# A change to a kernel

A Trainium2 kernel in raw Bass. Each change is traced through the code before it is run; then its result is given, and at the end why.

## The inputs

From the reference program:

~~~python
kernel_name = 'mk_pixart_resid_d2_seqx_r2_3b6e33'
~~~

The reference program's inputs, by name, type and shape:

~~~text
x: float32 [4, 2048, 512]
ctx_1024: float32 [4, 77, 512]
condB_tau: float32 [4]
fside_BxS2_0: float32 [4, 77]
L0_xcond_Wq: float32 [512, 512]
L0_xcond_bq: float32 [512]
L0_xcond_Wk: float32 [512, 512]
L0_xcond_bk: float32 [512]
L0_xcond_Wv: float32 [512, 512]
L0_xcond_bv: float32 [512]
L0_xcond_Wo: float32 [512, 512]
L0_xcond_bo: float32 [512]
L0_ffn_Win: float32 [512, 64]
L0_ffn_bin_: float32 [64]
L0_ffn_W1: float32 [64, 16]
L0_ffn_b1: float32 [64, 16]
L0_ffn_W2: float32 [64, 16]
L0_ffn_b2: float32 [64]
L0_ffn_Wout: float32 [64, 512]
L0_ffn_bout: float32 [512]
L1_xcond_Wq: float32 [512, 512]
L1_xcond_bq: float32 [512]
L1_xcond_Wk: float32 [512, 512]
L1_xcond_bk: float32 [512]
L1_xcond_Wv: float32 [512, 512]
L1_xcond_bv: float32 [512]
L1_xcond_Wo: float32 [512, 512]
L1_xcond_bo: float32 [512]
L1_ffn_ln_w: float32 [512]
L1_ffn_ln_b: float32 [512]
L1_ffn_Wqkv: float32 [1536, 512]
L1_ffn_Wout_l: float32 [512, 512]
L1_ffn_rt_q: float32 [1, 512]
L1_ffn_rt_kv: float32 [1, 512]
L1_ffn_gamma: float32 [512]
L1_ffn_Wq: float32 [512, 512]
L1_ffn_Wkv: float32 [1024, 512]
L1_ffn_Wout_h: float32 [512, 512]
L1_ffn_null_kv: float32 [2, 8, 64]
L1_ffn_null_q: float32 [512]
~~~

## The kernel

This version passes the check below. Parts that the changes do not touch are left out, as marked.

~~~python
import math
from contextlib import ExitStack
import concourse.bass as bass
from concourse import mybir
ALU = mybir.AluOpType
ACT = mybir.ActivationFunctionType
X = mybir.AxisListType.X
F = mybir.dt.float32
I32 = mybir.dt.int32
R = mybir.dt.float32r
B, S, D = 4, 2048, 512
NK = 77
NQ, NKV = 256, 512
NT = B * S // 128
NB = NT // 4
# ... lines 16 to 29 left out
class Banks:
    def __init__(self, pool):
        self.pool, self.turn, self.at, self.item = list(pool), 0, {}, {}
    def take(self, item):
        bank = self.pool[self.turn % len(self.pool)]
        self.turn += 1
        before = self.item.get(bank)
        self.item[bank], self.at[item] = item, bank
        return bank, before
# ... lines 39 to 50 left out
def mid(ap, n):
# ... lines 52 to 129 stand in the diff
        for k in range(19):
# ... lines 131 to 134 left out
def walk_b(prep=nothing, wl=nothing, scores=nothing, softexp=nothing, ptrans=nothing, pv=nothing, otrans=nothing,
           wo=nothing, loadxy=nothing, rt=nothing, gath=nothing, loadh=nothing):
# ... lines 137 to 145 left out
    for n in range(NT + 2):
        cur, p1, p2 = n < NT, 1 <= n <= NT, n >= 2
# ... lines 148 to 213 left out
def build(nc, a, out):
    PE, V, A, G, SY = nc.tensor, nc.vector, nc.scalar, nc.gpsimd, nc.sync
    Once.base.clear()
    pe, ve, ac, gp, sy = (Once(e) for e in (PE, V, A, G, SY))
    with ExitStack() as top:
        def sems(names):
            return [top.enter_context(nc.semaphore(s)) for s in names.split()]
# ... lines 221 to 239 left out
        def mms(outp, pairs):
            for i, (l, r) in enumerate(pairs):
                m = PE.matmul(outp, l, r, start=(i == 0), stop=(i == len(pairs) - 1))
            return m
        def mms3(outp, parts, first=True, final=True):
            for i, (lh, ll, rh, rl) in enumerate(parts):
                PE.matmul(outp, lh, rh, start=(first and i == 0), stop=False)
                PE.matmul(outp, lh, rl, start=False, stop=False)
                m = PE.matmul(outp, ll, rh, start=False, stop=(final and i == len(parts) - 1))
            return m
        def turn4(bank, src):
            for c in range(4):
                m = PE.transpose(ps[:, bank, 128 * c:128 * c + 128], src[:, 128 * c:128 * c + 128], ident[:, :])
            return m
        def quad(bank):
# ... lines 255 to 261 stand in the diff
        mvx = sb("mvx", [128, NT, 2])
        rsx = sb("rsx", [128, NT])
        comb = sb("comb", [128, NT])
# ... lines 265 to 267 left out
        xn = sb("xn", [128, 4, D])
# ... lines 269 to 271 left out
        at = arena("arena_x", 8192)
        xT = [at(f"xT{i}", 4096 * i, [128, 2, 4, D], R) for i in (0, 1)]
# ... lines 274 to 280 left out
        sb = alloc(pa)
        st, mv = sb("st", [128, 2, 4, 6]), sb("mv", [128, 2, 4, 2])
        vepsl, nm_, rs = sb("vepsl", [128, 2, 4]), sb("nm_", [128, 2, 4]), sb("rs", [128, 2, 4])
        Wq = [sb(f"Wq{i}", [128, 4, D], R) for i in (0, 1)]
        Wo = [sb(f"Wo{i}", [128, 4, D], R) for i in (0, 1)]
        Win = [sb(f"Win{i}", [128, 4, 128], R) for i in (0, 1)]
# ... lines 287 to 321 stand in the diff
        st_x3 = sems("st_x30 st_x31 st_x32 st_x33")
        pe_kv, pe_bias, pe_q, pe_s, pe_pt, pe_pv, pe_wo, pe_win, pe_wout = sems(
            "pe_kv pe_bias pe_q pe_s pe_pt pe_pv pe_wo pe_win pe_wout")
        pe_xt = sems("pe_xt0 pe_xt1")
        v_init, v_kv, v_feed, v_wlo, v_kb = sems("v_init v_kv v_feed v_wlo v_kb")
        v_eps, v_xlo = sems("v_eps0 v_eps1"), sems("v_xlo0 v_xlo1")
        v_sadd, v_max, v_den, v_olo, v_x, v_vx, v_sc, v_comb, v_acc, v_xf, v_bl = sems(
            "v_sadd v_max v_den v_olo v_x v_vx v_sc v_comb v_acc v_xf v_bl")
        a_whi, a_q, a_exp, a_pt, a_ohi, a_st, a_relu, a_zx = sems("a_whi a_q a_exp a_pt a_ohi a_st a_relu a_zx")
        a_ln, a_xhi = sems("a_ln0 a_ln1"), sems("a_xhi0 a_xhi1")
        g_chain, g_sub, g_norm, g_rx, g_cf = sems("g_chain g_sub g_norm g_rx g_cf")
# ... lines 333 to 339 stand in the diff
                 "xT": lambda s, u, t: (v_xlo[s], 4 * u + t + 1),
                 "Q": lambda u, c: (a_q, 4 * u + c + 1),
                 "win": lambda u: (a_st, u + 1),
                 "wout": lambda u, t: (v_xf, 4 * u + t + 1),
                 "S": lambda n, g: (v_sadd, 4 * n + g + 1),
                 "PT": lambda n, g: (a_pt, 4 * n + g + 1),
                 "PV": lambda n: (v_olo, n + 1),
                 "Wo": lambda n: (v_x, n + 1),
# ... lines 348 to 365 stand in the diff
            return n // 16
        def tensor_a():
            def setkv(L, k):
# ... lines 369 to 374 left out
                else:
# ... lines 376 to 378 left out
                    mms(ps[0:NK, p, :], [(ctxT[:, i, o:o + NK], wv[:, i, :]) for i in range(4)]).then_inc(pe_kv, 1)
            def turn(s, u, t):
                p = take("xT", s, u, t)
# ... lines 382 to 412 stand in the diff
                pe.wait_ge(a_q, 4 * u + 4)
                pe.wait_ge(v_kb, 4 * (kvi(n) + 1))
                mms(ps[:, p, 0:308], [(QT[:, u % 2, g, 128 * t:128 * t + 128],
                                       KB[kvi(n) % 2][:, g, :])]).then_inc(pe_s, 1)
            def ptrans(n, g):
# ... lines 418 to 423 left out
            def pv(n, f):
# ... lines 425 to 433 left out
            def wo(n):
                p = take("Wo", n)
                pe.wait_ge(v_olo, n + 1)
                pe.wait_ge(v_wlo, WO[n // NT])
                mms3(ps[:, p, :], [(OTp[0][:, n % 2, c, :], OTp[1][:, n % 2, c, :], Wo[0][:, c, :], Wo[1][:, c, :])
                                   for c in range(4)]).then_inc(pe_wo, 1)
            def wbias(k):
# ... lines 441 to 448 left out
                elif k == 9:
                    p = take("wbo")
                    pe.wait_ge(g_cf, 4)
                    mms(ps[:, p, :], [(cF[:, 128 * i:128 * i + 128], raw[:, i, 2 * D:3 * D])
                                      for i in range(4)]).then_inc(pe_bias, 1)
            for k in range(8):
# ... lines 455 to 464 stand in the diff
                    ve.wait_ge(pe_kv, 8 * L + k + 1)
                    ve.wait_ge(v_init, 2)
                    p = bank("K", L, k)
# ... lines 468 to 470 left out
                    m.then_inc(v_kv, 1)
                else:
                    b = k - 4
# ... lines 474 to 480 stand in the diff
                else:
                    ve.wait_ge(*x_loaded(u))
# ... lines 483 to 489 stand in the diff
                m.then_inc(v_chain, vc.up())
# ... lines 491 to 493 left out
                V.tensor_scalar(vepsl[:, s, :], mv[:, s, :, 1], 1e-5, None, ALU.add).then_inc(v_eps[s], 1)
            def low(s, u, t):
                ve.wait_ge(a_xhi[s], 4 * u + t + 1)
# ... lines 497 to 533 stand in the diff
                L, b = divmod(i, 4)
                ve.wait_ge(v_init, 1)
                ve.wait_ge(v_kv, 8 * L + 4)
                ve.wait_ge(pe_s, 64 * (i - 1))
# ... lines 538 to 552 stand in the diff
                ve.wait_ge(v_init, 3)
# ... lines 554 to 561 left out
            def norm(n):
                ve.wait_ge(a_exp, n + 1)
                V.tensor_reduce(dn[:, n % 2, :], Sb[:, n % 3, :].rearrange("p (h k) -> p h k", h=16), X,
# ... lines 565 to 575 stand in the diff
                ve.wait_ge(pe_wo, n + 1)
                ve.wait_ge(g_bias[0], n + 1)
                V.tensor_tensor(x, ps[:, bank("Wo", n), :], x, ALU.add).then_inc(v_x, 1)
# ... lines 579 to 587 left out
            def route(n):
                m = n - NT
                ve.wait_ge(a_zx, m + 1)
# ... lines 591 to 597 stand in the diff
                    ve.wait_ge(g_rx, m + 1)
                    V.tensor_tensor(comb[:, q], rsx[:, q], rsx[:, q], ALU.mult).then_inc(v_chain, vc.up())
# ... lines 600 to 603 left out
            def wbias(k):
# ... lines 605 to 609 left out
                elif k == 9:
                    ve.wait_ge(pe_bias, 4)
                    ve.wait_ge(g_bias[0], 2 * NT)
                    V.tensor_copy(bo[:, :], ps[:, bank("wbo"), :]).then_inc(v_bl, 1)
            V.memset(KB[0][:, :, :], 0.0)
# ... lines 615 to 621 stand in the diff
                setkv(0, k)
            for k in range(4):
                ve.wait_ge(a_whi, k + 1)
# ... lines 625 to 631 left out
            for k in range(4):
                ve.wait_ge(a_whi, k + 5)
                V.tensor_tensor(Wo[1][:, k, :], QT[:, 1, k, :], Wo[0][:, k, :].bitcast(F),
                                ALU.subtract).then_inc(v_wlo, 1)
            for k in range(4):
# ... lines 637 to 644 stand in the diff
                if s:
                    ac.wait_ge(v_x, 4 * u + t + 1)
# ... lines 647 to 709 stand in the diff
                if f:
# ... lines 711 to 722 stand in the diff
            A.dma_start(wk, a["wk1"]).then_inc(ld_wk, 16)
            ac.wait_ge(pe_kv, 8)
            A.dma_start(wv, a["wv1"]).then_inc(ld_wv, 16)
            ac.wait_ge(ld_wq, 16)
            for k in range(4):
                A.copy(Wq[0][:, k, :], QT[:, 0, k, :]).then_inc(a_whi, 1)
# ... lines 729 to 741 stand in the diff
                G.tensor_tensor(nm_[:, s, :], nm_[:, s, :], rs[:, s, :], ALU.mult).then_inc(g_nm[s], 1)
            def bias(s, u, t):
                row = cF if s else bo
# ... lines 745 to 764 stand in the diff
                    gp.wait_ge(v_max, n + 1)
                    G.tensor_tensor(sv, sv, last(mx[:, n % 2, :], NK), ALU.subtract).then_inc(g_sub, 1)
            def norm(n):
                sv = Sb[:, n % 3, :].rearrange("p (h k) -> p h k", h=16)
                gp.wait_ge(v_den, n + 1)
                G.tensor_tensor(sv, sv, last(dn[:, n % 2, :], NK), ALU.mult).then_inc(g_norm, 1)
            def wo(n):
# ... lines 772 to 777 left out
            def route(n):
# ... lines 779 to 785 left out
            def wbias(k):
                if k == 0:
                    gp.wait_ge(g_bias[1], NT)
                    for i in range(4):
                        G.tensor_copy(cF[:, 128 * i:128 * i + 128],
# ... lines 791 to 797 stand in the diff
                    sy.wait_ge(v_kv, 8 * L + k + 1)
                    SY.dma_start(Vd[L, k - 4], stage[:, :]).then_inc(st_V, 16)
            def kv(i, part):
# ... lines 801 to 804 left out
                sy.wait_ge(st_V, 64 * (L + 1))
                sy.wait_ge(pe_pv, 32 * (i - 1))
# ... lines 807 to 851 stand in the diff
                if n >= NT:
                    m = n - NT
                    sy.wait_ge(v_x, n + 1)
                    sy.wait_ge(st_x3[m % 4], 16 * (m // 4))
                    SY.dma_start(X3d[128 * m:128 * m + 128, :], x_of(n // 4)[:, n % 4, :]).then_inc(st_x3[m % 4], 16)
            def raws():
                sy.wait_ge(pe_q, 8 * NB)
                sy.wait_ge(pe_win, NB)
                for k in range(4):
                    SY.dma_start(raw[:, k, :], a["wqkv"][:, k, :]).then_inc(ld_raw, 16)
# ... lines 862 to 864 left out
            SY.dma_start(hh[0:NK, 0, :], a["bv0"]).then_inc(ld_ctx, 16)
            SY.dma_start(hh[0:NK, 1, :], a["bv1"]).then_inc(ld_ctx, 16)
            block(0)
# ... lines 868 to 882 stand in the diff
        vector_a()
# ... lines 884 to 888 left out
        at = arena("arena_w", 12288)
# ... lines 890 to 893 left out
        XH = at("XH", 8192, [128, 8, D])
        sb = alloc(top)
# ... lines 896 to 901 stand in the diff
        On = sb("OnB", [128, 2, D])
# ... lines 903 to 913 left out
        rout = sb("route", [128, 4, 128])
# ... lines 915 to 922 left out
        ld_w2, ld_h = sems("ld_w2 ld_h")
# ... lines 924 to 982 left out
        def tensor_b():
# ... lines 984 to 1018 left out
            def ptrans(n, q):
                p = take_b("PT", n, q)
                pe.wait_ge(ba_exp, n + 1)
                turn4(p, Sw[:, n % 2, 512 * q:512 * q + 512]).then_inc(b_pt, 1)
            def pv(n, p):
# ... lines 1024 to 1036 left out
                turn4(p, On[:, n % 2, :]).then_inc(b_ot, 1)
            def wo(n, part):
# ... lines 1039 to 1045 stand in the diff
                if part:
                    m.then_inc(b_wo, 1)
            def rt(k):
# ... lines 1049 to 1058 left out
                    m.then_inc(b_rt, 1)
                elif k < BITS - 2:
# ... lines 1061 to 1066 stand in the diff
                    p = take_b("rt", ITERS + k - BITS - 1)
                    pe.wait_ge(bv_z, 3 + ITERS - 1 + k - BITS)
# ... lines 1069 to 1082 left out
        def vector_b():
            def ln(n):
                ve.wait_ge(ld_xl[n % 6], 16 * (n // 6 + 1))
                ve.wait_ge(b_xt, n - 2)
                V.tensor_scalar(xn[:, n % 3, :], XL[:, n % 6, :], mvx[:, n, 0:1], comb[:, n:n + 1],
                                ALU.subtract, ALU.mult).then_inc(bv_ln, 1)
# ... lines 1089 to 1097 left out
                    V.tensor_tensor(xU[1][:, :, q], quad(bank_b("xT", n)), xU[0][:, :, q].bitcast(F),
                                    ALU.subtract).then_inc(bv_xlo, 1)
# ... lines 1100 to 1114 left out
            def scores(n, p):
                which = 1 if n % 16 == 0 else 2 if n % 16 == 15 else 0
                s = n % 2
# ... lines 1118 to 1124 stand in the diff
                if p:
# ... lines 1126 to 1128 left out
            def pv(n, p):
# ... lines 1130 to 1136 left out
            def wo(n, part):
                if part:
                    x = XY[:, n % 3, :]
                    ve.wait_ge(b_wo, n + 1)
                    ve.wait_ge(ld_xy[n % 3], 16 * (n // 3 + 1))
                    V.tensor_tensor(x, ps[:, bank_b("Wo", n), :], x, ALU.add).then_inc(bv_y, 1)
            def rt(k):
# ... lines 1144 to 1336 left out
            def ptrans(n, q):
                ac.wait_ge(b_pt, 4 * n + q + 1)
                ac.wait_ge(b_pv, 2 * n)
                A.copy(PU[:, 4 * q:4 * q + 4, :], quad(bank_b("PT", n, q))).then_inc(ba_pt, 1)
# ... lines 1341 to 1344 left out
            def softexp(n):
                ac.wait_ge(bg_sub, n + 1)
                A.activation(Sw[:, n % 2, :], Sw[:, n % 2, :], ACT.Exp).then_inc(ba_exp, 1)
# ... lines 1348 to 1360 left out
        def gpsimd_b():
# ... lines 1362 to 1381 left out
            def scores(n, p):
                if p:
                    sv = Sw[:, n % 2, :].rearrange("p (h n) -> p h n", h=8)
                    gp.wait_ge(bv_max, n + 1)
                    G.tensor_tensor(sv, sv, last(mw[:, n % 2, :], 256), ALU.subtract).then_inc(bg_sub, 1)
            def wo(n, part):
# ... lines 1388 to 1394 stand in the diff
            walk_b(prep=prep, scores=scores, wo=wo, gath=gath_g)
        def sync_b():
# ... lines 1397 to 1399 left out
            def prep(i, k):
                if k < 4 and 4 * i + k + 6 < NT:
                    load_xl(4 * i + k + 6)
# ... lines 1403 to 1406 left out
            def wo(n, part):
                if part:
                    sy.wait_ge(bv_y, n + 1)
                    SY.dma_start(Yd[128 * n:128 * n + 128, :], XY[:, n % 3, :]).then_inc(st_y[n % 3], 16)
                    sy.wait_ge(bg_yo, n + 1)
                    SY.dma_start(out[128 * n:128 * n + 128, :], yo[:, n % 2, :]).then_inc(st_o[n % 2], 16)
            def rt(k):
# ... lines 1414 to 1430 left out
                load_xl(n)
# ... lines 1432 to 1437 stand in the diff
            for k in range(2):
                sy.wait_ge(st_o[k], 16 * (NT // 2))
# ... lines 1440 to 1448 left out
        sb = alloc(pc)
# ... lines 1450 to 1582 left out
                    V.tensor_tensor(xh[1][:, :, q], quad(bank_c("xT", x)), xh[0][:, :, q].bitcast(F),
                                    ALU.subtract).then_inc(cv_xlo, 1)
# ... lines 1585 to 1602 left out
                V.tensor_reduce(m0[:, s, h:h + 1], ps[:, bank_c("S", m), :], X, ALU.max).then_inc(v_chain, vc.up())
# ... lines 1604 to 1623 left out
                V.tensor_tensor(o2, ps[:, bank_c("PV", x), 0:260].rearrange("p (h e) -> p h e", e=65), o2,
                                ALU.add).then_inc(cv_on2, 1)
# ... lines 1626 to 1640 left out
                V.scalar_tensor_tensor(oh[:, g % 2, :], ps[:, bank_c("Wo", g), :], fg[:, b % 3, qt:qt + 1],
                                       yg[:, b % 3, qt, :], ALU.mult, ALU.add).then_inc(c_fin, 1)
# ... lines 1643 to 1679 left out
            def wout(g):
                ac.wait_ge(c_ot, g + 1)
                ac.wait_ge(c_wo, g - 1)
                A.copy(OTh[0][:, g % 2, :, :], quad(bank_c("OT", g))).then_inc(ca_ohi, 1)
# ... lines 1684 to 1692 left out
            def wout(g):
                gp.wait_ge(c_fin, g + 1)
                G.indirect_dma_start(out, bass.IndirectOffsetOnAxis(idx[:, g:g + 1], 0), oh[:, g % 2, :],
                                     None).then_inc(sc[g % 2], 16)
# ... lines 1697 to 1750 left out
    cols = np.zeros((128, 16), np.float32)
# ... lines 1752 to 1790 left out
~~~

## The check

Each version is built for the chip and then run in the instruction-level simulator with its race detector on. The run must end, and the outputs must be finite and agree with the reference within bounds. A version can fail by a data race, a semaphore race, a deadlock, NaN or inf, wrong values, a read of memory that it has not written, or a refusal by the build. The simulator fills memory that was never written with NaN and refuses most reads of bytes that still belong to an earlier tile.

## Change 1, to the kernel above

~~~diff
--- before.py
+++ after.py
@@ -52,78 +52,85 @@
     return ap.unsqueeze(1).broadcast_to([ap.shape[0], n, ap.shape[1]])
 def nothing(*_):
     pass
-PREP = (0, 2, 4, 6, 8, 10, 12, 15, 17, 19, 21)
-LATE = (12, 13, 14, 15, 16, 17, 18, 19, 20, 21, 22)
-FEED = (0, 1, 2, 3, 4, 5, 6, 7, 8, 9, 10, 11, 12, 13, 14, 15, 16)
-def slot_a(z, prep, feed, kv, setkv, loadx, loadx19, new_q, new_o, raws, wbias):
+PREP = {"stats": (0,), "aggr": (1,), "rstd": (2,), "ln": (4, 5, 7, 9), "bias": (5, 6, 8, 10), "turn": (6, 8, 10, 12),
+        "low": (7, 9, 11, 13), "q": (16, 18, 20, 22)}
+FEED = {"stats": (0,), "aggr": (1,), "rstd": (2,), "ln": (4, 5, 7, 9), "bias": (5, 6, 8, 10), "turn": (6, 8, 10, 12),
+        "low": (7, 9, 11, 13), "win": (15,), "relu": (17, 19, 21, 23), "accu": (18, 20, 22, 24), "wout": (26, 27, 28, 29)}
+def slot_a(z, step):
     p, s = divmod(z, 24)
     if p == 0 and s < 8:
-        setkv(1, s)
-    if p == 15 and s < 4:
-        new_q(s)
-    if p == 16 and s == 14:
-        new_o()
-    if s == 9:
-        loadx(p)
-    if p == 17 and s == 18:
-        loadx19()
+        step("setkv", 1, s)
+    if p == 15 and s < 8:
+        step(("whi", "wlo")[s % 2], s // 2)
+    if p == 16 and 14 <= s < 18:
+        step("whi", 4 + s - 14)
+    if p == 16 and 15 <= s < 19:
+        step("wlo", 4 + s - 15)
+    if s == 21:
+        step("loadx", p)
     if p == 31:
         if s == 6:
-            raws()
+            step("raws")
         if 12 <= s < 22:
-            wbias(s - 12)
+            step("wbias", s - 12)
     if p < 31:
         if (p + 1) % 4 == 0 and s in (0, 3):
-            kv((p + 1) // 4, s // 3)
-        at = LATE if p in (15, 16, 17) else PREP
-        if s in at:
-            prep(p + 1, at.index(s))
-    f, s = divmod(z - 39, 24)
-    if 0 <= f < NB and s in FEED:
-        feed(f, FEED.index(s))
-def walk_a(scores=nothing, softexp=nothing, norm=nothing, ptrans=nothing, pv=nothing, wo=nothing, route=nothing,
-           prep=nothing, feed=nothing, kv=nothing, setkv=nothing, loadx=nothing, loadx19=nothing, new_q=nothing,
-           new_o=nothing, raws=nothing, wbias=nothing):
-    side = (prep, feed, kv, setkv, loadx, loadx19, new_q, new_o, raws, wbias)
-    kv(0, 0)
-    kv(0, 1)
-    for k in range(11):
-        prep(0, k)
+            step("kv", (p + 1) // 4, s // 3)
+        for name, at in PREP.items():
+            if s in at:
+                step(name, 0, p + 1, at.index(s))
+    for f in ((z - 39) // 24 - 1, (z - 39) // 24):
+        for name, at in FEED.items():
+            if 0 <= f < NB and z - 39 - 24 * f in at:
+                step(name, 1, f, at.index(z - 39 - 24 * f))
+def walk_a(**do):
+    def step(name, *key):
+        do.get(name, nothing)(*key)
+    step("kv", 0, 0)
+    step("kv", 0, 1)
+    for z in range(24):
+        for name, at in PREP.items():
+            if z in at:
+                step(name, 0, 0, at.index(z))
     for n in range(2 * NT + 4):
         cur, p1, p2, p3 = n < 2 * NT, 1 <= n <= 2 * NT, 2 <= n < 2 * NT + 2, 3 <= n < 2 * NT + 3
-        if n - 4 >= NT:
-            route(n - 4)
         if cur:
-            scores(n, 0)
-            scores(n, 1)
+            step("scores", n, 0)
+            step("scores", n, 1)
         if p1:
-            norm(n - 1)
+            step("softexp", n - 1)
+        if p3:
+            step("olo", n - 3)
         if p2:
-            ptrans(n - 2, 0)
+            step("ptrans", n - 2, 0)
         if cur:
-            scores(n, 2)
+            step("scores", n, 2)
         if p2:
-            ptrans(n - 2, 1)
+            step("ptrans", n - 2, 1)
         if cur:
-            scores(n, 3)
-        slot_a(6 * n, *side)
+            step("scores", n, 3)
+        if p1:
+            step("norm", n - 1)
+        slot_a(6 * n, step)
         if p2:
-            ptrans(n - 2, 2)
-        slot_a(6 * n + 1, *side)
+            step("ptrans", n - 2, 2)
+        slot_a(6 * n + 1, step)
         if p2:
-            ptrans(n - 2, 3)
+            step("ptrans", n - 2, 3)
         if p3:
-            wo(n - 3)
-        slot_a(6 * n + 2, *side)
+            step("wo", n - 3)
+        slot_a(6 * n + 2, step)
+        if 0 <= n - 4 - NT:
+            step("zrow", n - 4)
         if p2:
-            pv(n - 2, 0)
-        slot_a(6 * n + 3, *side)
+            step("pv", n - 2, 0)
+        slot_a(6 * n + 3, step)
         if p2:
-            pv(n - 2, 1)
-        if cur:
-            softexp(n)
-        slot_a(6 * n + 4, *side)
-        slot_a(6 * n + 5, *side)
+            step("pv", n - 2, 1)
+        slot_a(6 * n + 4, step)
+        if 0 <= n - 4 - NT:
+            step("route", n - 4)
+        slot_a(6 * n + 5, step)
 def slot_b(z, prep, gath):
     p, s = divmod(z, 16)
     if p + 1 < NB:
@@ -255,7 +262,7 @@
             return ps[:, bank, :].rearrange("p (c n) -> p c n", c=4)
         sb = alloc(top)
         ps = top.enter_context(nc.psum_tensor("ps", [128, 8, 512], F))
-        ident, grp, tri = sb("ident", [128, 128]), sb("grp", [128, 128]), sb("tri", [128, 128])
+        ident = sb("ident", [128, 128])
         mhalf = sb("mhalf", [128, 8])
         cols = sb("cols", [128, 16])
         scol = sb("scol", [128, 2, NT])
@@ -287,35 +294,35 @@
         OTp = [sb(f"OTp{i}", [128, 2, 4, 128], R) for i in (0, 1)]
         bq = sb("bq", [128, 2, 4])
         cF = sb("cF", [128, D])
-        rt_ = sb("rt", [128, 2, D])
         KT = [sb(f"KT{L}", [128, 4, B * NK]) for L in (0, 1)]
+        rt_ = KT[0][:, :, :].rearrange("p c n -> p (c n)")[:, 0:2 * D].rearrange("p (r d) -> p r d", r=2)
         KB = [sb(f"KB{s}", [128, 4, 4 * NK]) for s in (0, 1)]
         VS = sb("VS", [NK, 2, D])
         Wout = sb("Wout", [128, D])
         fcol = sb("fcol", [128, 32])
         dlt = sb("dlt", [128, B, NK])
-        XB = sb("XB", [128, 4, 4, D])
+        XB = sb("XB", [128, 5, 4, D])
         QT = sb("QT", [128, 2, 4, D])
         Sb = sb("Sb", [128, 3, 16 * NK])
         PT = sb("PT", [NK, 16, 128])
+        stage = PT[:, 0:4, :].rearrange("p c n -> p (c n)")
         mx, dn = sb("mx", [128, 2, 16]), sb("dn", [128, 2, 16])
         sTa = sb("sTa", [128, 3 * D])
         sT, junk, acc = (sTa[:, i * D:i * D + D] for i in (0, 1, 2))
-        stage = sb("vstage", [NK, D])
         hh = sb("hh", [128, 2, D])
-        zx = sb("zx", [128, D])
+        zx = xn[:, 2, :]
         sx = sb("sx", [128, 6])
         vx, nmx = sb("vx", [128, NT]), sb("nmx", [128, NT])
         kc = sb("kc", [128, 16])
         tau = kc[:, 12:16]
         ctxT = sTa[:, 0:4 * B * NK].rearrange("p (k n) -> p k n", k=4)
         b2t = sTa[0:64, 4 * B * NK:4 * B * NK + 128]
-        wk, wv = XB[:, 2, :, :], XB[:, 3, :, :]
-        win4 = zx[:, :].rearrange("p (k m) -> p k m", k=4)
+        wk, wv, spare = XB[:, 3, :, :], XB[:, 4, :, :], XB[:, NB % 5, :, :]
+        win4 = xn[:, 3, :].rearrange("p (k m) -> p k m", k=4)
         xin = a["x"].rearrange("(n t p) d -> n p t d", t=4, p=128)
         X2 = X2d.rearrange("(n t p) d -> n p t d", t=4, p=128)
         ld_ctx, ld_small, ld_wk, ld_wv, ld_wq, ld_wo, ld_win = sems("ld_ctx ld_small ld_wk ld_wv ld_wq ld_wo ld_win")
-        ld_x = sems("ld_x0 ld_x1 ld_x2 ld_x3")
+        ld_x = sems("ld_x0 ld_x1 ld_x2 ld_x3 ld_x4")
         ld_VS = sems("ld_VS0 ld_VS1")
         st_V, = sems("st_V")
         st_x2 = sems("st_x20 st_x21")
@@ -333,7 +340,8 @@
         g_nm, g_bias = sems("g_nm0 g_nm1"), sems("g_bias0 g_bias1")
         gc = Chain(g_chain)
         WQ, WO, WIN = (4, 16), (8, 20), 12
-        banks = Banks(range(8))
+        front, back = Banks(range(5)), Banks((5, 6, 7))
+        pool_a = {"S": front, "PT": front, "PV": front, "Wo": front}
         freed = {"K": lambda L, c: (v_kv, 8 * L + c + 1),
                  "V": lambda L, b: (v_kv, 8 * L + b + 5),
                  "b2": lambda: (v_feed, 3),
@@ -348,18 +356,18 @@
                  "wb": lambda k: (v_bl, k + 1),
                  "wbo": lambda: (v_bl, 3)}
         def take(kind, *key):
-            bank, before = banks.take((kind, *key))
+            bank, before = pool_a.get(kind, back).take((kind, *key))
             if before:
                 pe.wait_ge(*freed[before[0]](*before[1:]))
             return bank
         def bank(kind, *key):
-            return banks.at[kind, *key]
+            return pool_a.get(kind, back).at[kind, *key]
         def ring(u):
             return u if u < NB else u + 1
         def x_of(u):
-            return XB[:, ring(u) % 4, :, :]
+            return XB[:, ring(u) % 5, :, :]
         def x_loaded(u):
-            return ld_x[ring(u) % 4], 16 * (ring(u) // 4 + 1)
+            return ld_x[ring(u) % 5], 16 * (ring(u) // 5 + 1)
         def batch(n):
             return n % NT // 16
         def kvi(n):
@@ -382,31 +390,23 @@
                 pe.wait_ge(a_ln[s], 4 * u + t + 1)
                 pe.wait_ge(ld_ident, 16)
                 turn4(p, xn[:, 2 * s + t % 2, :]).then_inc(pe_xt[s], 1)
-            def prep(u, k):
-                if 3 <= k < 7:
-                    turn(0, u, k - 3)
-                elif k >= 7:
-                    c = k - 7
-                    p = take("Q", u, c)
-                    pe.wait_ge(v_xlo[0], 4 * u + 4)
-                    pe.wait_ge(v_wlo, WQ[u // NB])
-                    q = slice(128 * c, 128 * c + 128)
-                    mms3(ps[:, p, :], [(Wq[0][:, i, q], Wq[1][:, i, q], xT[0][:, 0, i, :], xT[1][:, 0, i, :])
-                                       for i in range(4)]).then_inc(pe_q, 1)
-            def feed(u, k):
-                if 3 <= k < 7:
-                    turn(1, u, k - 3)
-                elif k == 7:
-                    p = take("win", u)
-                    pe.wait_ge(v_xlo[1], 4 * u + 4)
-                    pe.wait_ge(v_wlo, WIN)
-                    mms3(ps[:, p, :], [(Win[0][:, i, :], Win[1][:, i, :], xT[0][:, 1, i, :], xT[1][:, 1, i, :])
-                                       for i in range(4)]).then_inc(pe_win, 1)
-                elif k >= 13:
-                    t = k - 13
-                    p = take("wout", u, t)
-                    pe.wait_ge(v_acc, 8 * (u + 1))
-                    mms(ps[:, p, :], [(acc[:, 128 * t:128 * t + 128], Wout[:, :])]).then_inc(pe_wout, 1)
+            def q(s, u, c):
+                p = take("Q", u, c)
+                pe.wait_ge(v_xlo[0], 4 * u + 4)
+                pe.wait_ge(v_wlo, WQ[u // NB])
+                k = slice(128 * c, 128 * c + 128)
+                mms3(ps[:, p, :], [(Wq[0][:, i, k], Wq[1][:, i, k], xT[0][:, 0, i, :], xT[1][:, 0, i, :])
+                                   for i in range(4)]).then_inc(pe_q, 1)
+            def win(s, u, t):
+                p = take("win", u)
+                pe.wait_ge(v_xlo[1], 4 * u + 4)
+                pe.wait_ge(v_wlo, WIN)
+                mms3(ps[:, p, :], [(Win[0][:, i, :], Win[1][:, i, :], xT[0][:, 1, i, :], xT[1][:, 1, i, :])
+                                   for i in range(4)]).then_inc(pe_win, 1)
+            def wout(s, u, t):
+                p = take("wout", u, t)
+                pe.wait_ge(v_acc, 8 * (u + 1))
+                mms(ps[:, p, :], [(acc[:, 128 * t:128 * t + 128], Wout[:, :])]).then_inc(pe_wout, 1)
             def scores(n, g):
                 u, t = divmod(n, 4)
                 p = take("S", n, g)
@@ -455,10 +455,9 @@
                 setkv(0, k)
             p = take("b2")
             pe.wait_ge(v_feed, 2)
-            pe.wait_ge(ld_small, 176)
+            pe.wait_ge(ld_small, 144)
             mms(ps[:, p, :], [(b2t[:, :], Wout[0:64, :])]).then_inc(pe_bias, 1)
-            walk_a(scores=scores, ptrans=ptrans, pv=pv, wo=wo, prep=prep, feed=feed, setkv=setkv,
-                   wbias=wbias)
+            walk_a(scores=scores, ptrans=ptrans, pv=pv, wo=wo, turn=turn, q=q, win=win, wout=wout, setkv=setkv, wbias=wbias)
         def vector_a():
             def setkv(L, k):
                 if k < 4:
@@ -474,7 +473,7 @@
                     ve.wait_ge(pe_kv, 8 * L + k + 1)
                     ve.wait_ge(st_V, 16 * (4 * L + b))
                     V.tensor_tensor(stage[:, :], ps[0:NK, bank("V", L, b), :], hh[0:NK, L, :], ALU.add).then_inc(v_kv, 1)
-            def stats(s, u):
+            def stats(s, u, t):
                 xb = x_of(u)
                 if s:
                     ve.wait_ge(v_x, 4 * u + 4)
@@ -483,7 +482,7 @@
                 for t in range(4):
                     m = V.bn_stats(st[:, s, t, :], xb[:, t, :])
                 m.then_inc(v_chain, vc.up())
-            def aggr(s, u):
+            def aggr(s, u, t):
                 ve.wait_ge(v_chain, vc.n)
                 for t in range(4):
                     m = V.bn_aggr(mv[:, s, t, :], st[:, s, t, :])
@@ -497,37 +496,22 @@
                 q = slice(128 * t, 128 * t + 128)
                 V.tensor_tensor(xT[1][:, s, :, q], quad(bank("xT", s, u, t)), xT[0][:, s, :, q].bitcast(F),
                                 ALU.subtract).then_inc(v_xlo[s], 1)
-            def prep(u, k):
-                if k == 0:
-                    stats(0, u)
-                elif k == 1:
-                    aggr(0, u)
-                elif 3 <= k < 7:
-                    low(0, u, k - 3)
-            def feed(u, k):
-                if k == 0:
-                    stats(1, u)
-                elif k == 1:
-                    aggr(1, u)
-                elif 3 <= k < 7:
-                    low(1, u, k - 3)
-                elif 8 <= k < 13:
-                    for j in range(max(1, 2 * (k - 8) - 1), 2 * (k - 8) + 1):
-                        ve.wait_ge(a_relu, 8 * u + j)
-                        h = hh[:, (j - 1) % 2, :]
-                        if j == 1:
-                            ve.wait_ge(pe_wout, 4 * u)
-                            V.tensor_scalar(acc, h, fcol[:, 16:17], None, ALU.mult).then_inc(v_acc, 1)
-                        else:
-                            ve.wait_ge(v_acc, 8 * u + j - 1)
-                            V.scalar_tensor_tensor(acc, h, fcol[:, 15 + j:16 + j], acc,
-                                                   ALU.mult, ALU.add).then_inc(v_acc, 1)
-                elif k >= 13:
-                    t = k - 13
-                    ve.wait_ge(pe_wout, 4 * u + t + 1)
-                    ve.wait_ge(g_bias[1], 4 * u + t + 1)
-                    x = x_of(u)[:, t, :]
-                    V.tensor_tensor(x, ps[:, bank("wout", u, t), :], x, ALU.add).then_inc(v_xf, 1)
+            def accu(s, u, k):
+                for j in (2 * k + 1, 2 * k + 2):
+                    ve.wait_ge(a_relu, 8 * u + j)
+                    h = hh[:, (j - 1) % 2, :]
+                    if j == 1:
+                        ve.wait_ge(pe_wout, 4 * u)
+                        V.tensor_scalar(acc, h, fcol[:, 16:17], None, ALU.mult).then_inc(v_acc, 1)
+                    else:
+                        ve.wait_ge(v_acc, 8 * u + j - 1)
+                        V.scalar_tensor_tensor(acc, h, fcol[:, 15 + j:16 + j], acc,
+                                               ALU.mult, ALU.add).then_inc(v_acc, 1)
+            def wout(s, u, t):
+                ve.wait_ge(pe_wout, 4 * u + t + 1)
+                ve.wait_ge(g_bias[1], 4 * u + t + 1)
+                x = x_of(u)[:, t, :]
+                V.tensor_tensor(x, ps[:, bank("wout", u, t), :], x, ALU.add).then_inc(v_xf, 1)
             def kv(i, part):
                 if part:
                     return
@@ -538,15 +522,11 @@
                 for k in range(4):
                     V.tensor_copy(KB[i % 2][32 * k:32 * k + 32, :, NK * k:NK * k + NK],
                                   KT[L][32 * k:32 * k + 32, :, NK * b:NK * b + NK]).then_inc(v_kb, 1)
-            def new_q(k):
+            def wlo(k):
+                w = (Wq, Wo)[k // 4]
                 ve.wait_ge(a_whi, 13 + k)
-                V.tensor_tensor(Wq[1][:, k, :], XB[:, 0, k, :], Wq[0][:, k, :].bitcast(F),
+                V.tensor_tensor(w[1][:, k % 4, :], spare[:, k % 4, :], w[0][:, k % 4, :].bitcast(F),
                                 ALU.subtract).then_inc(v_wlo, 1)
-            def new_o():
-                for k in range(4):
-                    ve.wait_ge(a_whi, 17 + k)
-                    V.tensor_tensor(Wo[1][:, k, :], XB[:, 0, k, :], Wo[0][:, k, :].bitcast(F),
-                                    ALU.subtract).then_inc(v_wlo, 1)
             def scores(n, g):
                 ve.wait_ge(pe_s, 4 * n + g + 1)
                 ve.wait_ge(pe_pt, 4 * (n - 2))
@@ -565,11 +545,10 @@
                                 ALU.add).then_inc(v_chain, vc.up())
                 ve.wait_ge(v_chain, vc.n)
                 V.reciprocal(dn[:, n % 2, :], dn[:, n % 2, :]).then_inc(v_den, 1)
-            def pv(n, f):
-                if f:
-                    ve.wait_ge(a_ohi, n + 1)
-                    V.tensor_tensor(OTp[1][:, n % 2, :, :], quad(bank("PV", n)), OTp[0][:, n % 2, :, :].bitcast(F),
-                                    ALU.subtract).then_inc(v_olo, 1)
+            def olo(n):
+                ve.wait_ge(a_ohi, n + 1)
+                V.tensor_tensor(OTp[1][:, n % 2, :, :], quad(bank("PV", n)), OTp[0][:, n % 2, :, :].bitcast(F),
+                                ALU.subtract).then_inc(v_olo, 1)
             def wo(n):
                 u, t = divmod(n, 4)
                 x = x_of(u)[:, t, :]
@@ -591,7 +570,7 @@
                 ve.wait_ge(ld_win, 32)
                 for r in range(2):
                     ve.wait_ge(v_sc, 2 * m + r)
-                    V.tensor_tensor_reduce(junk[:, :], zx[:, :], rt_[:, r, :], 1.0, 0.0, ALU.mult, ALU.add,
+                    V.tensor_tensor_reduce(junk[:, :], zx, rt_[:, r, :], 1.0, 0.0, ALU.mult, ALU.add,
                                            scol[:, r, m:m + 1]).then_inc(v_sc, 1)
                 if m % 4 == 3:
                     q = slice(m - 3, m + 1)
@@ -615,7 +594,7 @@
             V.memset(KB[1][:, :, :], 0.0).then_inc(v_init, 1)
             ve.wait_ge(ld_ctx, 64)
             V.tensor_scalar(kc[:, 12:16], kc[:, 8:12], ISQ, None, ALU.mult).then_inc(v_init, 1)
-            ve.wait_ge(ld_small, 176)
+            ve.wait_ge(ld_small, 144)
             V.tensor_scalar(dlt[:, :, :], dlt[:, :, :], ISQ, None, ALU.mult).then_inc(v_init, 1)
             ve.wait_ge(v_init, 1)
             for k in range(8):
@@ -637,8 +616,8 @@
                 ve.wait_ge(a_whi, k + 9)
                 V.tensor_tensor(Win[1][:, k, :], win4[:, k, :], Win[0][:, k, :].bitcast(F),
                                 ALU.subtract).then_inc(v_wlo, 1)
-            walk_a(scores=scores, norm=norm, pv=pv, wo=wo, route=route, prep=prep, feed=feed, kv=kv, setkv=setkv,
-                   new_q=new_q, new_o=new_o, wbias=wbias)
+            walk_a(scores=scores, norm=norm, olo=olo, wo=wo, route=route, stats=stats, aggr=aggr, low=low, accu=accu,
+                   wout=wout, kv=kv, setkv=setkv, wlo=wlo, wbias=wbias)
         def scalar_a():
             def ln(s, u, t):
                 ac.wait_ge(g_nm[s], u + 1)
@@ -647,63 +626,52 @@
                 else:
                     ac.wait_ge(*x_loaded(u))
                 ac.wait_ge(pe_xt[s], 4 * u + t - 1)
+                if s:
+                    ac.wait_ge(v_wlo, WIN)
                 A.activation(xn[:, 2 * s + t % 2, :], x_of(u)[:, t, :], ACT.Identity, bias=nm_[:, s, t:t + 1],
                              scale=rs[:, s, t:t + 1]).then_inc(a_ln[s], 1)
             def turn(s, u, t):
-                if t < 3:
-                    ln(s, u, t + 1)
                 ac.wait_ge(pe_xt[s], 4 * u + t + 1)
                 if s:
                     ac.wait_ge(pe_win, u)
                 else:
                     ac.wait_ge(pe_q, 4 * u)
                 A.copy(xT[0][:, s, :, 128 * t:128 * t + 128], quad(bank("xT", s, u, t))).then_inc(a_xhi[s], 1)
-            def prep(u, k):
-                if k == 2:
-                    ln(0, u, 0)
-                elif 3 <= k < 7:
-                    turn(0, u, k - 3)
-                elif k >= 7:
-                    c = k - 7
-                    ac.wait_ge(pe_q, 4 * u + c + 1)
-                    ac.wait_ge(pe_s, 16 * (u - 1))
-                    ac.wait_ge(ld_small, 176)
-                    if u < 2:
-                        ac.wait_ge(v_wlo, WO[0])
-                    A.activation(QT[:, u % 2, c, :], ps[:, bank("Q", u, c), :], ACT.Identity,
-                                 bias=bq[:, u // NB, c:c + 1]).then_inc(a_q, 1)
-            def feed(u, k):
-                if k == 2:
-                    ln(1, u, 0)
-                elif 3 <= k < 7:
-                    turn(1, u, k - 3)
-                elif k == 7:
-                    ac.wait_ge(pe_win, u + 1)
-                    ac.wait_ge(pe_kv, 16)
-                    A.copy(sT, ps[:, bank("win", u), :]).then_inc(a_st, 1)
-                elif 8 <= k < 13:
-                    ac.wait_ge(a_st, u + 1)
-                    ac.wait_ge(v_feed, 2)
-                    ac.wait_ge(v_kv, 16)
-                    for j in range(max(0, 2 * (k - 8) - 1), min(2 * (k - 8) + 1, 8)):
-                        ac.wait_ge(v_acc, 8 * u + j - 1)
-                        A.activation(hh[:, j % 2, :], sT, ACT.Relu, bias=fcol[:, 8 + j:9 + j],
-                                     scale=fcol[:, j:j + 1]).then_inc(a_relu, 1)
-            def new_q(k):
-                ac.wait_ge(ld_x[0], 80)
-                ac.wait_ge(pe_q, 4 * NB)
-                A.copy(Wq[0][:, k, :], XB[:, 0, k, :]).then_inc(a_whi, 1)
-            def new_o():
-                ac.wait_ge(ld_wo, 32)
-                ac.wait_ge(pe_wo, NT)
-                for k in range(4):
-                    A.copy(Wo[0][:, k, :], XB[:, 0, k, :]).then_inc(a_whi, 1)
+            def q(s, u, c):
+                ac.wait_ge(pe_q, 4 * u + c + 1)
+                ac.wait_ge(pe_s, 16 * (u - 1))
+                ac.wait_ge(ld_small, 144)
+                if u < 2:
+                    ac.wait_ge(v_wlo, WO[0])
+                A.activation(QT[:, u % 2, c, :], ps[:, bank("Q", u, c), :], ACT.Identity,
+                             bias=bq[:, u // NB, c:c + 1]).then_inc(a_q, 1)
+            def win(s, u, t):
+                ac.wait_ge(pe_win, u + 1)
+                ac.wait_ge(pe_kv, 16)
+                A.copy(sT, ps[:, bank("win", u), :]).then_inc(a_st, 1)
+            def relu(s, u, k):
+                ac.wait_ge(a_st, u + 1)
+                ac.wait_ge(v_feed, 2)
+                ac.wait_ge(v_kv, 16)
+                for j in (2 * k, 2 * k + 1):
+                    ac.wait_ge(v_acc, 8 * u + j - 1)
+                    A.activation(hh[:, j % 2, :], sT, ACT.Relu, bias=fcol[:, 8 + j:9 + j],
+                                 scale=fcol[:, j:j + 1]).then_inc(a_relu, 1)
+            def whi(k):
+                if k < 4:
+                    ac.wait_ge(ld_x[NB % 5], 16 * (NB // 5 + 1))
+                    ac.wait_ge(pe_q, 4 * NB)
+                else:
+                    ac.wait_ge(ld_wo, 32)
+                    ac.wait_ge(pe_wo, NT)
+                A.copy((Wq, Wo)[k // 4][0][:, k % 4, :], spare[:, k % 4, :]).then_inc(a_whi, 1)
             def softexp(n):
                 ac.wait_ge(g_sub, n + 1)
                 A.activation(Sb[:, n % 3, :], Sb[:, n % 3, :], ACT.Exp).then_inc(a_exp, 1)
             def ptrans(n, g):
                 ac.wait_ge(pe_pt, 4 * n + g + 1)
                 ac.wait_ge(pe_pv, 2 * (n - 1) + g // 2 + 1)
+                ac.wait_ge(st_V, 128)
                 A.copy(PT[:, 4 * g:4 * g + 4, :],
                        ps[0:NK, bank("PT", n, g), :].rearrange("p (c n) -> p c n", c=4)).then_inc(a_pt, 1)
             def pv(n, f):
@@ -711,12 +679,14 @@
                     ac.wait_ge(pe_pv, 2 * n + 2)
                     ac.wait_ge(pe_wo, n - 1)
                     A.copy(OTp[0][:, n % 2, :, :], quad(bank("PV", n))).then_inc(a_ohi, 1)
-            def route(n):
+            def zrow(n):
                 m = n - NT
                 ac.wait_ge(g_rx, m + 1)
                 ac.wait_ge(v_sc, 2 * m)
-                A.activation(zx[:, :], x_of(n // 4)[:, n % 4, :], ACT.Identity, bias=nmx[:, m:m + 1],
+                ac.wait_ge(pe_xt[1], NT)
+                A.activation(zx, x_of(n // 4)[:, n % 4, :], ACT.Identity, bias=nmx[:, m:m + 1],
                              scale=rsx[:, m:m + 1]).then_inc(a_zx, 1)
+            A.preload_act_table_set("natural_log_exp_and_others")
             A.dma_start(wk, a["wk0"]).then_inc(ld_wk, 16)
             A.dma_start(wv, a["wv0"]).then_inc(ld_wv, 16)
             ac.wait_ge(pe_kv, 4)
@@ -729,13 +699,12 @@
             ac.wait_ge(ld_wo, 16)
             for k in range(4):
                 A.copy(Wo[0][:, k, :], QT[:, 1, k, :]).then_inc(a_whi, 1)
-            ac.wait_ge(ld_win, 32)
+            ac.wait_ge(ld_win, 16)
             for k in range(4):
                 A.copy(Win[0][:, k, :], win4[:, k, :]).then_inc(a_whi, 1)
-            walk_a(softexp=softexp, ptrans=ptrans, pv=pv, route=route, prep=prep, feed=feed, new_q=new_q,
-                   new_o=new_o)
+            walk_a(softexp=softexp, ptrans=ptrans, pv=pv, zrow=zrow, ln=ln, turn=turn, q=q, win=win, relu=relu, whi=whi)
         def gpsimd_a():
-            def aggr(s, u):
+            def rstd(s, u, t):
                 gp.wait_ge(v_eps[s], u + 1)
                 G.tensor_tensor(rs[:, s, :], vepsl[:, s, :], mhalf[:, 0:4], ALU.pow).then_inc(g_chain, gc.up())
                 gp.wait_ge(g_chain, gc.n)
@@ -745,20 +714,11 @@
                 if s:
                     gp.wait_ge(v_feed, 3)
                 else:
-                    gp.wait_ge(ld_small, 176)
+                    gp.wait_ge(ld_small, 144)
                     gp.wait_ge(ld_wq, 16 * (u // NB + 1))
                 gp.wait_ge(a_ln[s], 4 * u + t + 1)
                 x = x_of(u)[:, t, :]
                 G.tensor_tensor(x, x, row[:, :], ALU.add).then_inc(g_bias[s], 1)
-            def some(s, u, k):
-                if k == 1:
-                    aggr(s, u)
-                elif 2 <= k < 6:
-                    bias(s, u, k - 2)
-            def prep(u, k):
-                some(0, u, k)
-            def feed(u, k):
-                some(1, u, k)
             def scores(n, g):
                 if g == 3:
                     sv = Sb[:, n % 3, :].rearrange("p (h k) -> p h k", h=16)
@@ -791,7 +751,7 @@
                                       lnwb[:, 4 + i:5 + i].broadcast_to([128, 128])).then_inc(g_cf, 1)
             G.memset(mhalf[:, :], -0.5).then_inc(g_chain, gc.up())
             gp.wait_ge(g_chain, gc.n)
-            walk_a(scores=scores, norm=norm, wo=wo, route=route, prep=prep, feed=feed, wbias=wbias)
+            walk_a(scores=scores, norm=norm, wo=wo, route=route, rstd=rstd, bias=bias, wbias=wbias)
         def sync_a():
             def setkv(L, k):
                 if k >= 4:
@@ -807,45 +767,45 @@
                 SY.dma_start(VS[:, s, :], Vd[L, b]).then_inc(ld_VS[s], 16)
             def block(u):
                 if u < NB:
-                    SY.dma_start(x_of(u), xin[u]).then_inc(ld_x[ring(u) % 4], 16)
+                    SY.dma_start(x_of(u), xin[u]).then_inc(ld_x[ring(u) % 5], 16)
                 else:
                     sy.wait_ge(st_x2[u % 2], 16 * ((u - NB) // 2 + 1))
-                    SY.dma_start(x_of(u), X2[u - NB]).then_inc(ld_x[ring(u) % 4], 16)
+                    SY.dma_start(x_of(u), X2[u - NB]).then_inc(ld_x[ring(u) % 5], 16)
             def loadx(p):
                 if p == 0:
                     sy.wait_ge(pe_kv, 12)
-                    block(2)
+                    block(3)
                 elif p == 1:
                     sy.wait_ge(pe_kv, 16)
-                    block(3)
-                elif p < 14:
-                    sy.wait_ge(st_x2[p % 2], 16 * ((p - 2) // 2 + 1))
-                    block(p + 2)
-                elif p == 14:
-                    sy.wait_ge(st_x2[0], 16 * 7)
-                    SY.dma_start(XB[:, 0, :, :], a["wq1"]).then_inc(ld_x[0], 16)
+                    block(4)
                 elif p < 18:
                     sy.wait_ge(st_x2[p % 2], 16 * ((p - 2) // 2 + 1))
-                    block(p + 1)
-                elif p < 30:
+                    if p == 13:
+                        SY.dma_start(spare, a["wq1"]).then_inc(ld_x[NB % 5], 16)
+                    else:
+                        block(p + 3 if p < 13 else p + 2)
+                    if p == 12:
+                        sy.wait_ge(v_kb, 16)
+                        SY.dma_start(rt_, a["rt"]).then_inc(ld_win, 16)
+                    if p == 17:
+                        sy.wait_ge(v_wlo, WO[1])
+                        block(20)
+                elif p < 29:
                     done_x(p - 2)
-                    block(p + 2)
-            def loadx19():
-                sy.wait_ge(v_wlo, WO[1])
-                block(19)
+                    block(p + 3)
             def done_x(u):
                 sy.wait_ge(a_zx, 4 * (u - NB) + 4)
                 for t in range(4):
                     m = 4 * (u - NB) + t
                     sy.wait_ge(st_x3[t], 16 * (m // 4 + 1))
-            def new_q(k):
+            def wlo(k):
                 if k == 3:
                     sy.wait_ge(v_wlo, WQ[1])
-                    SY.dma_start(XB[:, 0, :, :], a["wo1"]).then_inc(ld_wo, 16)
+                    SY.dma_start(spare, a["wo1"]).then_inc(ld_wo, 16)
                     sy.wait_ge(g_bias[0], NT)
                     SY.dma_start(bo[:, :], a["bo1"]).then_inc(ld_wq, 16)
-            def feed(u, k):
-                if k == 16:
+            def wout(s, u, t):
+                if t == 3:
                     sy.wait_ge(v_xf, 4 * u + 4)
                     SY.dma_start(X2[u], x_of(u)).then_inc(st_x2[u % 2], 16)
             def wo(n):
@@ -868,15 +828,15 @@
             SY.dma_start(QT[:, 0, :, :], a["wq0"]).then_inc(ld_wq, 16)
             for dst, src in ((bq[:, :, :], "bq"), (fcol[:, :], "fcol"), (Wout[:, :], "wout"), (cF[:, :], "bout"),
                              (bo[:, :], "bo0"), (dlt[:, :, :], "delta"), (lnwb[:, :], "lnwb"), (gam[:, :], "gam"),
-                             (grp[:, :], "c_grp"), (tri[:, :], "c_tri"), (cols[:, :], "cols")):
+                             (cols[:, :], "cols")):
                 SY.dma_start(dst, a[src]).then_inc(ld_small, 16)
             SY.dma_start(QT[:, 1, :, :], a["wo0"]).then_inc(ld_wo, 16)
             block(1)
             SY.dma_start(win4, a["win"]).then_inc(ld_win, 16)
-            SY.dma_start(rt_[:, :, :], a["rt"]).then_inc(ld_win, 16)
+            block(2)
             for k in range(8):
                 setkv(0, k)
-            walk_a(wo=wo, feed=feed, kv=kv, setkv=setkv, loadx=loadx, loadx19=loadx19, new_q=new_q, raws=raws)
+            walk_a(wo=wo, wout=wout, kv=kv, setkv=setkv, loadx=loadx, wlo=wlo, raws=raws)
             for i in range(4):
                 sy.wait_ge(st_x3[i], 16 * NB)
         tensor_a()
@@ -896,6 +856,7 @@
         fg, ss = sb("fg", [128, 3, 6]), sb("ss", [128, 3, 8])
         sth, mvh, rsh = sb("sth", [128, 6, 6]), sb("mvh", [128, 6, 2]), sb("rsh", [128, 6])
         half = sb("half", [128, 8])
+        grp, tri = sb("grp", [128, 128]), sb("tri", [128, 128])
         pb = ExitStack()
         sb = alloc(pb)
         OT = sb("OT", [128, 2, 4, 128])
@@ -1039,7 +1000,7 @@
                 if part == 0:
                     take_b("Wo", n)
                     pe.wait_ge(ba_ot, n + 1)
-                    pe.wait_ge(ld_w2, 48)
+                    pe.wait_ge(ld_w2, 80)
                 p = bank_b("Wo", n)
                 for c in (2 * part, 2 * part + 1):
                     m = PE.matmul(ps[:, p, :], OT[:, n % 2, c, :], Wlo[:, c, :], start=(c == 0), stop=(c == 3))
@@ -1061,6 +1022,7 @@
                     it, part_ = lse(k)
                     if part_ == 2:
                         p = take_b("rt", it)
+                        pe.wait_ge(ld_w2, 80)
                         pe.wait_ge(ba_e, it)
                         PE.matmul(ps[:, p, 0:1], grp[:, :], part, start=True, stop=True).then_inc(b_rt, 1)
                 elif BITS < k < BITS + 31:
@@ -1118,7 +1080,7 @@
                 b0 = bank_b("S", n, p)
                 ve.wait_ge(b_s, 2 * n + p + 1)
                 ve.wait_ge(b_pt, 4 * (n - 1))
-                ve.wait_ge(ld_w2, 48)
+                ve.wait_ge(ld_w2, 80)
                 V.tensor_tensor(Sw[:, s, 1024 * p:1024 * p + 1024].rearrange("p (j n) -> p j n", j=4),
                                 ps[:, b0:b0 + 2, :].rearrange("p b (k n) -> p (b k) n", k=2),
                                 mid(msk[:, which, :], 4), ALU.add).then_inc(bv_sadd, 1)
@@ -1388,7 +1350,7 @@
                 if part:
                     gp.wait_ge(bv_y, n + 1)
                     gp.wait_ge(st_o[n % 2], 16 * (n // 2))
-                    gp.wait_ge(ld_w2, 48)
+                    gp.wait_ge(ld_w2, 80)
                     G.tensor_tensor(yo[:, n % 2, :], XY[:, n % 3, :], nulq[:, :], ALU.add).then_inc(bg_yo, 1)
             G.memset(half[:, :], 0.5)
             G.memset(VU[:, :, :, :], 1.0).then_inc(bg_one, 1)
@@ -1432,6 +1394,8 @@
             SY.dma_start(Wlo[:, :, :], a["wlo"]).then_inc(ld_w2, 16)
             SY.dma_start(msk[:, :, :], a["c_mask"]).then_inc(ld_w2, 16)
             SY.dma_start(nulq[:, :], a["nulq"]).then_inc(ld_w2, 16)
+            SY.dma_start(grp[:, :], a["c_grp"]).then_inc(ld_w2, 16)
+            SY.dma_start(tri[:, :], a["c_tri"]).then_inc(ld_w2, 16)
             walk_b(prep=prep, loadxy=loadxy, wo=wo, rt=rt, loadh=loadh)
             for k in range(3):
                 sy.wait_ge(st_y[k], 16 * ((NT - 1 - k) // 3 + 1))
~~~

### Trace

1. Hunks in order.
- Schedule: `slot_a`/`walk_a` become named steps with offset tables. `softexp(n-1)`, `olo(n-3)`, `zrow` and `route` get new positions.
- Memory: `grp`/`tri` leave phase A; `rt_` becomes a view of `KT[0]`; `XB` goes from 4 to 5 slots; `stage` becomes a view of `PT`; `zx` and `win4` become `xn[:, 2]` and `xn[:, 3]`; `wk`/`wv` take slots 3/4; `spare` is slot 1.
- PSUM: one pool of 8 banks becomes `front` (5) and `back` (3).
- Waits: `ld_small` 176→144, `ld_win` 32→16 for Win, `ld_w2` 48→80, and new waits on `st_V` 128, `pe_xt[1]` NT, `v_wlo` WIN and `v_kb` 16.
- ScalarE gains `preload_act_table_set`.
- Sync gets new `loadx`, `wlo` and load order. Phase B loads `grp`/`tri`.

2. DMA counts. The small list has bq, fcol, wout, cF, bo0, delta, lnwb, gam, cols: 9 × 16 = 144. `ld_w2` has wlo, msk, nulq, grp, tri: 80. `ld_win` has win (16), then rt at p=12 (32). ScalarE needs only win and waits 16; `route` still waits 32. All counts agree. Waits inside left-out lines cannot be seen.

3. Space. `XB` adds 4·512·4 = 8192 bytes. Removed in phase A: grp/tri 1024, rt 4096, stage 2048, zx 2048, so 9216. The total falls by 1024 bytes. Phase B receives the same 1024 that it held before.

4. Ring of five, `ring(u)=u` or `u+1`. `loadx(p)` is at z=24p+21, and the X2 store of u=p-2 is at 39+24(p-2)+29 = 24p+20, one slot earlier.
- p=2: waits u=0 stored, block(5), slot 0: right.
- p=12: waits u=10, block(15), slot 0: right.
- p=13: waits `st_x2[1]` 96 (u=11, slot 1), loads wq1 into slot 1. `ld_x[1]` then holds rings 1, 6, 11, 16 = 64, and `whi` waits 16·(3+1)=64.
- p=14: block(16), ring 17, slot 2, freed by u=12; `x_loaded` is 64, the fourth load.
- p=17: block(19), slot 0, freed by u=15 (128); then `v_wlo` 20 frees slot 1 for block(20), whose count is 80.
- p=18: `done_x(16)`, block(21), slot 2. p=28: `done_x(26)`, block(31), ring 32, slot 2, same slot as ring 27. The ring holds.

5. Start of the ring. wk/wv are in slots 3/4; block(2) goes to untouched slot 2. block(3) waits `pe_kv` 12 (the last wk1 read), block(4) waits 16 (the last wv1 read). They are first needed at z=48 and 72 and issued at 21 and 45.

6. Can `Wq`/`Wo` be replaced too soon or block? `whi(0..3)` at z=360..366 waits `pe_q` 64, reached by q(15) at z≤358. `wlo(3)` at 367 brings `v_wlo` to 16; sync then loads wo1 and bo1. GpSimd's `bias(0,16,0)` at z=365 waits `ld_wq` 32, which sync supplies at 367. Does anything before 367 need later GpSimd work? `softexp(60)` needs `g_sub` 61 and ptrans(59) needs `g_norm` 60, both from iteration 60 before slot 360. `wo(58)` needs `g_bias[0]` 59. No cycle. `whi(4)` at 398 waits `pe_wo` 64; wo(63) stands in iteration 66 just before slot 398. `wlo(7)` is at 402, and wo(64) is after slot 403.

7. `stage` in `PT[:, 0:4]`: 512 floats on 77 partitions. Eight stores make `st_V` 128; the last is issued at z=7 and ScalarE first writes PT at iteration 2. `ac.wait_ge(st_V, 128)` orders that write, and VectorE's stage reuse keeps its `st_V` wait.

8. `rt_` in `KT[0]`: 1024 of 1232 floats. `kv(0..3)` read KT[0] and give `v_kb` 16, the last at p=11; sync waits 16 at p=12. `kv(4)` and later read KT[1]. No printed read of KT[0] follows.

9. `win4` in `xn[:, 3]`: feed `ln` waits `v_wlo` 12, so the Win subtraction has read it. `zx` in `xn[:, 2]`: `zrow(64)` runs at iteration 68, between slots 410 and 411, waiting `pe_xt[1]` 64. The last feed turn is at 399+12=411, later in the walk. Is that a cycle? PE needs `a_ln[1]` 64, from ScalarE's ln at 408, ahead of zrow. Its back bank is that of q(17,3) (takes at 405 t0, 406 q3, 407 t1, 409 t2, 411 t3), freed by ScalarE at 406. Turn 2 reuses turn 0's bank, freed by low at 406. pv(66,0) precedes it on PE and its ptrans evacuations precede zrow; pv's own left-out lines are not guessed at. wo(65) needs olo(65), whose `a_ohi` came in iteration 67. No cycle appears. `v_sc` 2m guards later zx writes.

10. Front pool. Iteration 2 takes 3,4,0,1,2,3,4,0,1; iteration 3 takes 2,3,4,0,1,2,3,4,0,1, then ten takes repeat. PT(1,1) reuses PV(0)'s bank and needs `v_olo` 1: `olo(0)` stands after scores(3,1), and its `a_ohi` is from iteration 2. In steady state S2 reuses Wo's bank (`v_x`, previous iteration). Tail: n=128 PT3 reuses Wo(124), n=129 PT3 reuses Wo(125), both already evacuated in an earlier iteration.

11. Back pool. K/V cycle over 5,6,7; `b2` reuses V(0,1), `v_kv` 6. Takes modulo 24: turn and win at 6, turns 8,10,12; q 16..22 with wout 17..20; feed turns 21,23,1,3. The tightest is a turn at 6 reused at 10, with low at 7. The PSUM reader pair ScalarE then VectorE is ordered by `a_xhi`, and PE by `v_xlo`, so no bank conflict arises.

12. MLP. relu(0) at offset 17 issues j=0,1, accu(0) at 18, relu(1) at 19 waits `v_acc` 8u+1. For j=0 the wait is 8u-1, exactly the last reader of `hh[0]`. accu(3) at 24 precedes wout at 26. `hh` and `acc` remain ordered.

13. `grp`/`tri`: the printed grp matmul waits `ld_w2` 80, and PE issues tri uses later in program order behind that wait. Uses in left-out lines cannot be judged.

14. `preload_act_table_set("natural_log_exp_and_others")`: the set name is real; the Trainium skill's ScalarE page says it holds both exp and ln, with cheap functions as filler in every set. The Trainium skill does not say whether the builder has this method, so some build risk stays.

15. Weighing: no printed line fails. The riskiest new access is zrow's write of `xn[:, 2]`, closed by `ac.wait_ge(pe_xt[1], NT)` with ln issued ahead of it. The forecast is a pass, with the residue in hidden waits and the preload call.

Verdict before the run: it passes the check (chance of passing: 80 in 100).

### Result

The version passed the check.

## Why change 1 passed

A near version deadlocked:

~~~text
DeadlockException: Deadlock detected!
simulate(): machine quiescent with 40 timeline(s) still parked — deadlock:
  core 0 I-13658: parked on SemWait { wait: SyncWait { sync_type: semaphore, id: 111, ant_name: Some("ld_win"), wait_mode: sem_ge_imm, wait_value: Some(32), wait_reg: None }, receive_overhead_ns: 7 }
  core 0 I-17937: parked on SemWait { wait: SyncWait { sync_type: semaphore, id: 130, ant_name: Some("pe_pt"), wait_mode: sem_ge_imm, wait_value: Some(270), wait_reg: None }, receive_overhead_ns: 8 }
[cut]
~~~

From that version to this one:

~~~diff
--- before.py
+++ after.py
@@ -785,9 +785,10 @@
                     else:
                         block(p + 3 if p < 13 else p + 2)
+                    if p == 12:
+                        sy.wait_ge(v_kb, 16)
+                        SY.dma_start(rt_, a["rt"]).then_inc(ld_win, 16)
                     if p == 17:
                         sy.wait_ge(v_wlo, WO[1])
                         block(20)
-                        sy.wait_ge(v_kb, 16)
-                        SY.dma_start(rt_, a["rt"]).then_inc(ld_win, 16)
                 elif p < 29:
                     done_x(p - 2)
~~~

The easiest place to break is the late load of `rt_`, now a view of `KT[0]`. It must come after the KB copies that read `KT[0]`, yet without needing work behind VectorE's `route(64)`, which waits `ve.wait_ge(ld_win, 32)` in iteration 68, after slot 412.

Here sync loads it under `if p == 12:`, at slot 24·12+21 = 309. `sy.wait_ge(v_kb, 16)` needs `kv(0)` to `kv(3)`, the last at slot 264. Sync's queue needs nothing from beyond `route(64)` to get there.

The near version put the same two lines under `if p == 17:`, slot 429. Sync is in order: before them stand its `v_xf` 64 wait in `wout` at slot 428 and the `st_x2[1]` 128 wait. Both need VectorE's `wout` for u=15, at slots 425 to 428, behind `route(64)` in VectorE's queue. VectorE waits for sync and sync for VectorE.

The message shows `ld_win` parked at 32. `pe_pt` at 270 is 4·67+1+1, ScalarE's `ptrans(67, 1)` in iteration 69, likely a follower of the stopped VectorE. The message names no engine, so matching I-13658 to `route(64)` is likely, though that is the only printed wait for 32 on `ld_win`. The deciding rule, in-order queues with a wait before its own supplier, comes from the code and, for VectorE's queue, the skill's strict FIFO statement, which does not name sync's queue.

The trace in hindsight. The forecast was right. Steps 2 and 8 settle the count ("rt at p=12 (32)") and the overwrite of `KT[0]` (`v_kb` 16), but neither tests whether the load at slot 309 comes before `route(64)` after slot 412. That deadlock risk was left unexamined.

Step 11 is false: "The tightest is a turn at 6 reused at 10". The q bank taken at 16 is reused by `wout` at 18, and the `wout` bank taken at 17 is reused at 19; their releases stand in those earlier slots, so the conclusion survives.

Step 13 leans on unprinted `tri` uses, step 9 leaves part of `pv` open, and step 14 left the builder's `preload_act_table_set` in doubt. The pass settles that call and shows no fault in the hidden waits under the simulator; a chip was not run.

To carry over. When a load moves into another buffer's freed space, bound its issue on both sides: after the last old reader, and not behind anything that needs work behind the first consumer's wait. Check that no wait ahead of it on the issuing queue depends on work behind that consumer.
